# A change to a kernel

A Trainium2 kernel in raw Bass. Each change is traced through the code before it is run; then its result is given, and at the end why.

## The inputs

From the reference program:

~~~python
kernel_name = 'mk_adaln_ffn_d1_seqx_r8_42eab4'
~~~

The reference program's inputs, by name, type and shape:

~~~text
x: float32 [64, 32, 512]
cond_128: float32 [64, 128]
L0_cond_W0: float32 [128, 128]
L0_cond_b0: float32 [128]
L0_cond_W1: float32 [128, 128]
L0_cond_b1: float32 [128]
L0_cond_W2: float32 [128, 8]
L0_cond_b2: float32 [8]
L0_cond_weight: float32 [8, 32, 32, 1]
L0_cond_bias_k: float32 [8, 32]
L0_ffn_gate_w: float32 [512, 8]
L0_ffn_up_w: float32 [512, 1024]
L0_ffn_down_w: float32 [1024, 512]
L0_ffn_fc1_w: float32 [512, 256]
L0_ffn_fc2_w: float32 [256, 512]
L0_ffn_expert_w: float32 [256, 256]
L0_ffn_ln_gamma: float32 [512]
L0_ffn_ln_beta: float32 [512]
~~~

## The kernel

This version passes the check below. Parts that the changes do not touch are left out, as marked.

~~~python
import concourse.bass as bass
from concourse import mybir
from contextlib import ExitStack
def adaln_ffn_kernel(
    nc: bass.Bass,
    x: bass.AP,
    mlp: bass.AP,
    kernels: bass.AP,
    latents: bass.AP,
    experts: bass.AP,
    up_w: bass.AP,
    down_w: bass.AP,
    affine: bass.AP,
    out: bass.AP,
):
    fp32 = mybir.dt.float32
    f32r = mybir.dt.float32r
    ALU = mybir.AluOpType
    ACT = mybir.ActivationFunctionType
    AX = mybir.AxisListType
    NB, C, HID = x.shape
    D = mlp.shape[0]
    K = mlp.shape[1] - NB - 2 * D - 2
    LO, K2 = slice(0, K), 2 * K
    ONE_BITS = 0x3F800000
    INT = up_w.shape[1]
    LAT = experts.shape[0]
    NE = latents.shape[1] - LAT
    P = 128
    G = P // C
    NT = NB // G
    TB = 4
    TOK = TB * P
    NBLK = NT // TB
    HC, IC, LC = HID // P, INT // P, LAT // P
    EPS = 1e-5
    WB = 4
    UP_COLS = [(0, 1), (1, 1), (2, 2), (4, 2), (6, 2)]
    DNC = IC // 4
    UP_BANK = [m % WB for m in range(IC)]
    LAT_BANK = [0, 1]
    GATE_BANK = 2
    MIX_BANK = [3, 5, 7, 0]
    MIX0_BANK = [5, 4, 5, 4]
    x_v = x.rearrange("(n g) c h -> (g c) n h", g=G)
    out_v = out.rearrange("(n g) c h -> (g c) n h", g=G)
# ... lines 47 to 51 left out
    aggb_dram = nc.dram_tensor("aggb_dram", (NB * C,), fp32).ap()
    ctx = ExitStack()
    with ctx:
        def sb(name, shape, dt=fp32):
            return ctx.enter_context(nc.sbuf_tensor(name, shape, dt))
        def sem(name):
            return ctx.enter_context(nc.semaphore(name))
        up_hi = sb("up_hi", [P, HC, INT], f32r)
        up_lo = sb("up_lo", [P, HC, INT], f32r)
        down_hi = sb("down_hi", [P, IC, HID], f32r)
        down_lo = sb("down_lo", [P, IC, HID], f32r)
        fc1_hi = sb("fc1_hi", [P, HC, LAT], f32r)
        fc1_lo = sb("fc1_lo", [P, HC, LAT], f32r)
        q_hi = sb("q_hi", [P, LC, HID], f32r)
        q_lo = sb("q_lo", [P, LC, HID], f32r)
        h_hi = sb("h_hi", [P, HC, TOK], f32r)
        h_lo = sb("h_lo", [P, HC, TOK], f32r)
        sq_hi = sb("sq_hi", [P, IC, TOK], f32r)
        sq_lo = sb("sq_lo", [P, IC, TOK], f32r)
        lat_hi = sb("lat_hi", [P, LC, TOK], f32r)
        lat_lo = sb("lat_lo", [P, LC, TOK], f32r)
        x_cur = sb("x_cur", [P, TB, HID])
        h_full = sb("h_full", [P, 2, TOK])
        relu_sq = sb("relu_sq", [P, 2, TOK])
        y_buf = sb("y_buf", [P, 2, HID])
        late = sb("late", [P, IC * HID])
        up_raw = late[:, :].rearrange("p (k n) -> p k n", k=HC)
        down_raw = late[:, :].rearrange("p (k n) -> p k n", k=IC)
        x_beta = late[:, 0:TB * HID].rearrange("p (t n) -> p t n", t=TB)
        out_buf = late[:, TB * HID:2 * TB * HID].rearrange("p (t n) -> p t n", t=TB)
        top8 = sb("top8", [P, TB, NE])
        top2 = sb("top2", [P, TB])
        stats = sb("stats", [P, 6])
# ... lines 85 to 92 left out
        beta_b = affine_sb[:, 1, :]
        latents_sb = sb("latents_sb", [P, HC, LAT + NE])
        fc1_raw = latents_sb[:, :, 0:LAT]
        gate_raw = latents_sb[:, :, LAT:LAT + NE]
        experts_sb = sb("experts_sb", [P, LC, LAT + HID])
        expert_T = experts_sb[:, :, 0:LAT]
        fc2_raw = experts_sb[:, :, LAT:LAT + HID]
# ... lines 100 to 132 left out
        aggb_rows = sb("aggb_rows", [NB, C])
        h_sum = [h_full[:, 0, :], h_full[:, 1, :], experts_sb[:, 0, 0:TOK], experts_sb[:, 1, 0:TOK]]
        gate_rows = sb("gate_rows", [P, TB, C])
        ident = sb("ident", [P, P])
# ... lines 137 to 140 left out
        ps = ctx.enter_context(nc.psum_tensor("ps", [P, 8, TOK], fp32))
        H1 = ps[:, 4, 64:64 + NB]
        H2 = ps[:, 4, 128:128 + NB]
        LOGIT = ps[0:NB, 2, 0:K]
        ATT_T = ps[0:K2, 4, 256:256 + NB]
        ATT_P = ps[:, 3, 0:NT * K].rearrange("p (t k) -> p t k", k=K)
        WEIGHT_T = ps[:, 5, 0:K * C]
        IDLE = ps[:, 0, 0:2 * P]
        GATE = ps[:, GATE_BANK, 0:P].rearrange("p (t r) -> p t r", t=TB)
        AGGB_ROWS = ps[0:NB, 2, 0:C]
        Q = [ps[:, 6, :], ps[:, 7, :]]
        def shared(t):
            return ps[:, 4 + t % 2, :]
        def routed(t):
            return ps[:, 6 + t % 2, :]
        def last_shared(half):
            return [shared(TB - 1), ps[:, LAT_BANK[0], :]][half][:, 0:HID // 2]
        mlp_loaded = sem("mlp_loaded")
        weight_loaded = sem("weight_loaded")
        bias_loaded = sem("bias_loaded")
        experts_loaded = sem("experts_loaded")
        x_loaded = sem("x_loaded")
        up_loaded = [sem(f"up_loaded{i}") for i in range(len(UP_COLS))]
        latents_loaded = sem("latents_loaded")
        down_loaded = [sem(f"down_loaded{i}") for i in range(4)]
# ... lines 166 to 190 left out
        first_terms_ready = sem("first_terms_ready")
        first_agg_ready = sem("first_agg_ready")
        next_terms_ready = sem("next_terms_ready")
        next_agg_ready = sem("next_agg_ready")
        q_done = sem("q_done")
        q_hi_ready = sem("q_hi_ready")
        q_lo_ready = sem("q_lo_ready")
        attb_ready = sem("attb_ready")
        attb_hi_ready = sem("attb_hi_ready")
        attb_lo_ready = sem("attb_lo_ready")
        rows_done = sem("rows_done")
        rows_copied = sem("rows_copied")
        rows_stored = sem("rows_stored")
        aggb_loaded = sem("aggb_loaded")
        mix0_act = sem("mix0_act")
        mix0_dve = sem("mix0_dve")
        up_hi_ready = sem("up_hi_ready")
        up_lo_ready = sem("up_lo_ready")
        fc1_hi_ready = sem("fc1_hi_ready")
        fc1_lo_ready = sem("fc1_lo_ready")
        down_hi_ready = sem("down_hi_ready")
        down_lo_ready = sem("down_lo_ready")
        mix_ready = sem("mix_ready")
        mix_done = sem("mix_done")
        h_ready = sem("h_ready")
        h_hi_ready = sem("h_hi_ready")
        h_lo_ready = sem("h_lo_ready")
        up_done = sem("up_done")
        relu_done = sem("relu_done")
        square_done = sem("square_done")
        sq_hi_ready = sem("sq_hi_ready")
        sq_lo_ready = sem("sq_lo_ready")
        lat_done = sem("lat_done")
        lat_hi_ready = sem("lat_hi_ready")
        lat_lo_ready = sem("lat_lo_ready")
        gate_done = sem("gate_done")
        gate_copied = sem("gate_copied")
        gate_turned = sem("gate_turned")
        top8_done = sem("top8_done")
        top2_done = sem("top2_done")
        routed_done = sem("routed_done")
        scaled_done = sem("scaled_done")
        shared_done = sem("shared_done")
        y_done = sem("y_done")
        stats_done = sem("stats_done")
        mv_done = sem("mv_done")
        rstd_done = sem("rstd_done")
        gamma_done = sem("gamma_done")
        final_done = sem("final_done")
        xbeta_ready = sem("xbeta_ready")
        def wait_past(eng, semaphore, value):
            if not (isinstance(value, int) and value == 0):
                eng.wait_ge(semaphore, value)
        block = ctx.enter_context(nc.Block())
        @block.sync
        def _(sp):
            sp.dma_start(mlp_sb[:, :], mlp).then_inc(mlp_loaded, 16)
            sp.dma_start(experts_sb[:, :, :], experts_v).then_inc(experts_loaded, 16)
            def load_up(i):
                m, n = UP_COLS[i]
                cols = slice(m * P, (m + n) * P)
                sp.dma_start(up_raw[:, :, cols], up_v[:, :, cols]).then_inc(up_loaded[i], 16)
            load_up(0)
            sp.dma_start(x_cur[:, :, :], x_v[:, 0:TB, :]).then_inc(x_loaded, 16)
            for i in range(1, len(UP_COLS)):
                load_up(i)
            sp.wait_ge(rows_copied, 1)
# ... lines 258 to 267 left out
            def load_next_x(b):
                sp.wait_ge(mix_done, HC * (b + 1))
                sp.wait_ge(xbeta_ready, b + 1)
                sp.dma_start(x_cur[:, :, :], x_v[:, bass.ds((b + 1) * TB, TB), :]).then_inc(x_loaded, 16)
            def store_block(b, tiles=TB):
                for t in range(tiles):
                    sp.wait_ge(final_done, TB * b + t + 1)
                    sp.dma_start(out_v[:, bass.ds(b * TB + t, 1), :],
                                 out_buf[:, t:t + 1, :]).then_inc(stored[t], 16)
# ... lines 277 to 288 left out
        def _(pool):
# ... lines 290 to 296 left out
            pool.wait_ge(attT_copied, 1)
            for part in (0, 1):
                cols = slice(part * TOK // 2, (part + 1) * TOK // 2)
                seqs = slice(part * TOK // C // 2, (part + 1) * TOK // C // 2)
                nc.gpsimd.tensor_tensor(
                    att_bias[:, cols].rearrange("k (b o) -> k b o", o=C),
                    att_T[:, seqs].unsqueeze(2).to_broadcast([K2, TOK // C // 2, C]),
                    bias_raw.unsqueeze(1).to_broadcast([K2, TOK // C // 2, C]),
                    ALU.mult).then_inc(attb_ready, 1)
            for part in (0, 1):
                cols = slice(part * TOK // 2, (part + 1) * TOK // 2)
                pool.wait_ge(attb_hi_ready, part + 1)
                nc.gpsimd.tensor_tensor(bias_parts[LO, cols], att_bias[LO, cols], bias_parts[LO, cols].bitcast(fp32),
                                        ALU.subtract).then_inc(attb_lo_ready, 1)
# ... lines 311 to 313 left out
            def next_mix(b):
                pool.wait_ge(mix_done, HC * (b + 1))
                pool.wait_ge(xbeta_ready, b + 1)
                pool.wait_ge(next_agg_ready, b + 1)
                for g in range(G):
                    if g > 0:
                        pool.wait_ge(mix_ready, G * b + g)
                    r = slice(g * C, (g + 1) * C)
                    nc.gpsimd.tensor_copy(mix[r, :, r], agg[r, bass.ds((b + 1) * TB, TB), :]).then_inc(mix_ready, 1)
            def x_plus_beta(b):
                pool.wait_ge(x_loaded, 16 * (b + 1))
                wait_past(pool, final_done, TB * b)
                nc.gpsimd.tensor_tensor(x_beta, x_cur[:, :, :],
                                        beta_b.unsqueeze(1).to_broadcast([P, TB, HID]),
                                        ALU.add).then_inc(xbeta_ready, 1)
            def inverse_deviations(b):
                for t in range(TB):
                    pool.wait_ge(mv_done, 2 * (TB * b + t + 1))
                    nc.gpsimd.tensor_tensor(rstd[:, :], mv[:, 1:2], half[:, :], ALU.pow).then_inc(rstd_done, 1)
# ... lines 333 to 335 left out
            def pool_block(b):
                x_plus_beta(b)
                next_mix(b)
                pool.wait_ge(mix_ready, G * (b + 1))
                inverse_deviations(b)
# ... lines 341 to 346 left out
        def _(act):
# ... lines 348 to 357 left out
            nc.scalar.activation(warm[:, :], warm[:, :], ACT.Exp).then_inc(warmed, 1)
            act.wait_ge(logit_done, 1)
            act.wait_ge(max_done, 1)
            nc.scalar.activation(att_exp[:, :], LOGIT, ACT.Exp, bias=neg_max[:, :],
                                 accum_out=exp_sum[:, :]).then_inc(exp_done, 1)
            act.wait_ge(inv_done, 1)
            nc.scalar.mul(att[:, :, :], att_exp[:, :].unsqueeze(1).to_broadcast([NB, 2, K]),
                          exp_inv[:, 0:1]).then_inc(att_done, 1)
            act.wait_ge(attT_done, 1)
            nc.scalar.copy(att_T[:, :], ATT_T).then_inc(attT_copied, 1)
            def split_up(i):
                m, n = UP_COLS[i]
                cols = slice(m * P, (m + n) * P)
                act.wait_ge(up_loaded[i], 16)
                nc.scalar.copy(up_hi[:, :, cols], up_raw[:, :, cols]).then_inc(up_hi_ready, n)
            def q_high(lc):
                act.wait_ge(q_done, lc + 1)
                nc.scalar.copy(q_hi[:, lc, :], Q[lc]).then_inc(q_hi_ready, 1)
            def mix_high(b):
                for c in range(HC):
                    act.wait_ge(h_ready, HC * (b - 1) + c + 1)
                    nc.scalar.copy(h_hi[:, c, :], h_sum[c]).then_inc(h_hi_ready, 1)
            def first_mix_high(c):
                act.wait_ge(mix_done, c + 1)
                nc.scalar.copy(h_hi[:, c, :], ps[:, MIX0_BANK[c], :]).then_inc(h_hi_ready, 1)
            split_up(0)
            for half in (0, 1):
                cols = slice(half * TOK // 2, (half + 1) * TOK // 2)
                act.wait_ge(dve_const, 4)
                act.wait_ge(attb_ready, half + 1)
                nc.scalar.copy(bias_parts[:, cols], att_bias[:, cols]).then_inc(attb_hi_ready, 1)
            act.wait_ge(rows_done, 1)
            nc.scalar.copy(aggb_rows[:, :], AGGB_ROWS).then_inc(rows_copied, 1)
            act.wait_ge(first_terms_ready, 1)
            nc.scalar.copy(att_P[:, :, :], ATT_P).then_inc(attP_copied, 1)
            act.wait_ge(const_ready, 2)
            act.wait_ge(first_agg_ready, 1)
            for g in (0, 1):
                r = slice(g * C, (g + 1) * C)
                nc.scalar.copy(mix[r, :, r], agg[r, 0:TB, :]).then_inc(mix0_act, 1)
            split_up(1)
            first_mix_high(0)
            split_up(2)
            first_mix_high(1)
            first_mix_high(2)
            first_mix_high(3)
            split_up(3)
            split_up(4)
            act.wait_ge(latents_loaded, 16)
            nc.scalar.copy(fc1_hi[:, :, :], fc1_raw).then_inc(fc1_hi_ready, 1)
            def relu_square(b, m):
                act.wait_ge(up_done, IC * b + m + 1)
                wait_past(act, sq_lo_ready, IC * b + max(m - 1, 0))
                nc.scalar.activation(relu_sq[:, m % 2, :], ps[:, UP_BANK[m], :], ACT.Relu).then_inc(relu_done, 1)
                act.wait_ge(relu_done, IC * b + m + 1)
                nc.scalar.activation(relu_sq[:, m % 2, :], relu_sq[:, m % 2, :], ACT.Square).then_inc(square_done, 1)
            def latent_gate(b):
                for lc in range(LC):
                    act.wait_ge(lat_done, LC * b + lc + 1)
                    nc.scalar.copy(lat_hi[:, lc, :], ps[:, LAT_BANK[lc], :]).then_inc(lat_hi_ready, 1)
                act.wait_ge(gate_done, G * (b + 1))
                nc.scalar.copy(gate_rows[:, :, :], GATE).then_inc(gate_copied, 1)
            def scale_routed(b):
                act.wait_ge(top2_done, b + 1)
                for t in range(TB):
                    act.wait_ge(routed_done, TB * b + t + 1)
                    wait_past(act, final_done, TB * b + max(t - 1, 0))
                    nc.scalar.mul(y_buf[:, t % 2, :], routed(t), top2[:, t:t + 1]).then_inc(scaled_done, 1)
            def down_high(i):
                ks = slice(i * DNC, (i + 1) * DNC)
                act.wait_ge(down_loaded[i], 16)
                nc.scalar.copy(down_hi[:, ks, :], down_raw[:, ks, :]).then_inc(down_hi_ready, 1)
            for m in range(IC):
                relu_square(0, m)
                if m in (0, 1):
                    q_high(m)
                if m in (2, 3, 4, 5):
                    down_high(m - 2)
            latent_gate(0)
            mix_high(1)
            scale_routed(0)
            with act.Fori(1, NBLK - 1) as b:
                for m in range(IC):
                    relu_square(b, m)
                latent_gate(b)
                mix_high(b + 1)
                scale_routed(b)
            for m in range(IC):
                relu_square(NBLK - 1, m)
            latent_gate(NBLK - 1)
            scale_routed(NBLK - 1)
        @block.vector
        def _(dve):
            nc.vector.memset(idle[:, :].bitcast(mybir.dt.uint32), ONE_BITS).then_inc(dve_const, 1)
            nc.vector.memset(warm[:, :], 0.0).then_inc(dve_const, 1)
            nc.vector.memset(ones[:, :].bitcast(mybir.dt.uint32), ONE_BITS).then_inc(dve_const, 1)
            nc.vector.memset(bias_rows.bitcast(mybir.dt.uint32), 0).then_inc(dve_const, 1)
            dve.wait_ge(const_ready, 1)
            nc.vector.tensor_reduce(sel_g[:, :], ident[0:NB, 0:NB].rearrange("b (t g) -> b g t", g=G), AX.X,
                                    ALU.add).then_inc(sel_g_ready, 1)
            nc.vector.tensor_reduce(in_tile[:, :], ident[0:NB, 0:NB].rearrange("b (t g) -> b t g", g=G), AX.X,
                                    ALU.add).then_inc(sel_g_ready, 1)
            dve.wait_ge(sel_g_ready, 1)
# ... lines 461 to 478 left out
                                  ).then_inc(weightT_copied, 1)
            dve.wait_ge(weightT_copied, 1)
            dve.wait_ge(attP_done, 1)
            nc.vector.tensor_tensor(
                first_terms, weight_T[:, :, :].unsqueeze(1).to_broadcast([P, TB, C, K]),
                ATT_P[:, 0:TB, :].unsqueeze(2).to_broadcast([P, TB, C, K]), ALU.mult).then_inc(first_terms_ready, 1)
            dve.wait_ge(first_terms_ready, 1)
            nc.vector.tensor_reduce(agg[:, 0:TB, :], first_terms, AX.X, ALU.add).then_inc(first_agg_ready, 1)
            def split_up(m, n=1):
                cols = slice(m * P, (m + n) * P)
                dve.wait_ge(up_hi_ready, m + n)
                nc.vector.tensor_tensor(up_lo[:, :, cols], up_raw[:, :, cols],
                                        up_hi[:, :, cols].bitcast(fp32), ALU.subtract).then_inc(up_lo_ready, n)
            def q_low(lc):
                dve.wait_ge(q_hi_ready, lc + 1)
                nc.vector.tensor_tensor(q_lo[:, lc, :], Q[lc], q_hi[:, lc, :].bitcast(fp32),
                                        ALU.subtract).then_inc(q_lo_ready, 1)
            def mix_bias(b, c):
                dve.wait_ge(mix_done, HC * b + c + 1)
                nc.vector.tensor_tensor(h_sum[c], ps[:, MIX_BANK[c], :],
                                        agg_b[:, bass.ds(b * TOK, TOK)], ALU.add).then_inc(h_ready, 1)
            def first_mix_low(c):
                dve.wait_ge(h_hi_ready, c + 1)
                nc.vector.tensor_tensor(h_lo[:, c, :], ps[:, MIX0_BANK[c], :], h_hi[:, c, :].bitcast(fp32),
                                        ALU.subtract).then_inc(h_lo_ready, 1)
            def next_aggregate(b):
                if isinstance(b, int) and b == 0:
                    dve.wait_ge(attP_copied, 1)
                    dve.wait_ge(mix0_act, 2)
                else:
                    dve.wait_ge(mix_ready, G * b)
                nc.vector.tensor_tensor(
                    next_terms, weight_T[:, :, :].unsqueeze(1).to_broadcast([P, TB, C, K]),
                    att_P[:, bass.ds((b + 1) * TB, TB), :].unsqueeze(2).to_broadcast([P, TB, C, K]),
                    ALU.mult).then_inc(next_terms_ready, 1)
                dve.wait_ge(next_terms_ready, b + 1)
                nc.vector.tensor_reduce(agg[:, bass.ds((b + 1) * TB, TB), :], next_terms, AX.X, ALU.add).then_inc(next_agg_ready, 1)
            def mix_low(b, c):
                dve.wait_ge(h_hi_ready, HC * b + c + 1)
                nc.vector.tensor_tensor(h_lo[:, c, :], h_sum[c], h_hi[:, c, :].bitcast(fp32),
                                        ALU.subtract).then_inc(h_lo_ready, 1)
            dve.wait_ge(const_ready, 2)
            dve.wait_ge(first_agg_ready, 1)
            for g in (2, 3):
                r = slice(g * C, (g + 1) * C)
                nc.vector.tensor_copy(mix[r, :, r], agg[r, 0:TB, :]).then_inc(mix0_dve, 1)
            split_up(0)
            split_up(1)
            first_mix_low(0)
            split_up(2)
            split_up(3)
            first_mix_low(1)
            first_mix_low(2)
            first_mix_low(3)
            split_up(4, 2)
            split_up(6, 2)
            def split_square(b, m):
                dve.wait_ge(square_done, IC * b + m + 1)
                nc.vector.tensor_copy(sq_hi[:, m, :], relu_sq[:, m % 2, :]).then_inc(sq_hi_ready, 1)
                dve.wait_ge(sq_hi_ready, IC * b + m + 1)
                nc.vector.tensor_tensor(sq_lo[:, m, :], relu_sq[:, m % 2, :], sq_hi[:, m, :].bitcast(fp32),
                                        ALU.subtract).then_inc(sq_lo_ready, 1)
            def latent_low(b):
                for lc in range(LC):
                    dve.wait_ge(lat_hi_ready, LC * b + lc + 1)
                    nc.vector.tensor_tensor(lat_lo[:, lc, :], ps[:, LAT_BANK[lc], :],
                                            lat_hi[:, lc, :].bitcast(fp32), ALU.subtract).then_inc(lat_lo_ready, 1)
            def top_two(b):
                dve.wait_ge(gate_copied, b + 1)
                nc.vector.transpose(logits[:, :, :].rearrange("p t e -> p (t e)"),
                                    gate_rows[:, :, :].rearrange("p t r -> p (t r)")).then_inc(gate_turned, 1)
                dve.wait_ge(latents_loaded, 16)
                dve.wait_ge(gate_turned, b + 1)
                for t in range(TB):
                    nc.vector.max(out=top8[:, t, :], in_=logits[:, t, 0:NE]).then_inc(top8_done, 1)
                dve.wait_ge(top8_done, TB * (b + 1))
                nc.vector.tensor_tensor(top2[:, :], top8[:, :, 0], top8[:, :, 1], ALU.add).then_inc(top2_done, 1)
            def normalise(b, t):
                n = TB * b + t + 1
                y = y_buf[:, t % 2, :]
                dve.wait_ge(scaled_done, n)
# ... lines 560 to 577 left out
            def normalise_last():
# ... lines 579 to 582 left out
                dve.wait_ge(scaled_done, n)
                for i, cols in enumerate(halves):
                    dve.wait_ge(shared_done, n + i)
                    nc.vector.tensor_tensor(y[:, cols], last_shared(i), y[:, cols], ALU.add).then_inc(y_done, 1)
                    dve.wait_ge(y_done, n + i)
                    nc.vector.bn_stats(out=last_stats[:, i, :], in_=y[:, cols]).then_inc(stats_done, 1)
                dve.wait_ge(stats_done, n + 1)
                nc.vector.bn_aggr(out=mv[:, :], in_=last_stats[:, :, :]).then_inc(mv_done, 1)
                dve.wait_ge(mv_done, 2 * n - 1)
                nc.vector.tensor_scalar(mv[:, 1:2], mv[:, 1:2], EPS, None, ALU.add).then_inc(mv_done, 1)
                nc.vector.scalar_tensor_tensor(out=y, in0=y, scalar=mv[:, 0:1], in1=gamma_b,
                                               op0=ALU.subtract, op1=ALU.mult).then_inc(gamma_done, 1)
                dve.wait_ge(gamma_done, n)
                dve.wait_ge(rstd_done, n)
                dve.wait_ge(xbeta_ready, b + 1)
                dve.wait_ge(stored[t], 16 * b)
                for cols in halves:
                    nc.vector.scalar_tensor_tensor(out=out_buf[:, t, cols], in0=y[:, cols], scalar=rstd[:, :],
                                                   in1=x_beta[:, t, cols], op0=ALU.mult,
                                                   op1=ALU.add).then_inc(final_done, 1)
            def down_low(i):
                ks = slice(i * DNC, (i + 1) * DNC)
                dve.wait_ge(down_hi_ready, i + 1)
                nc.vector.tensor_tensor(down_lo[:, ks, :], down_raw[:, ks, :], down_hi[:, ks, :].bitcast(fp32),
                                        ALU.subtract).then_inc(down_lo_ready, 1)
            next_aggregate(0)
            for m in range(IC):
                split_square(0, m)
                if m in (0, 1):
                    q_low(m)
                if m in (2, 3, 4, 5):
                    down_low(m - 2)
            latent_low(0)
            dve.wait_ge(aggb_loaded, 16)
            mix_bias(1, 0)
            mix_bias(1, 1)
            top_two(0)
            mix_low(1, 0)
            mix_bias(1, 2)
            mix_low(1, 1)
            mix_bias(1, 3)
            mix_low(1, 2)
            mix_low(1, 3)
            for t in range(TB):
                normalise(0, t)
            with dve.Fori(1, NBLK - 1) as b:
                for m in range(IC):
                    split_square(b, m)
                next_aggregate(b)
                latent_low(b)
                mix_bias(b + 1, 0)
                mix_bias(b + 1, 1)
                top_two(b)
                mix_low(b + 1, 0)
                mix_bias(b + 1, 2)
                mix_low(b + 1, 1)
                mix_bias(b + 1, 3)
                mix_low(b + 1, 2)
                mix_low(b + 1, 3)
                for t in range(TB):
                    normalise(b, t)
            for m in range(IC):
                split_square(NBLK - 1, m)
            latent_low(NBLK - 1)
            top_two(NBLK - 1)
            for t in range(TB - 1):
                normalise(NBLK - 1, t)
            normalise_last()
        @block.tensor
        def _(pe):
            def stay_warm(n):
                for i in range(n):
                    nc.tensor.matmul(IDLE, idle[:, 0:P], idle[:, :], start=True, stop=True)
            def fold_expert(lc, half, m):
                cols = slice(half * HID // 2, (half + 1) * HID // 2)
                return nc.tensor.matmul(Q[lc][:, cols], expert_T[:, m, lc * P:(lc + 1) * P],
                                        fc2_raw[:, m, cols], start=(m == 0), stop=(m == LC - 1))
            pe.wait_ge(dve_const, 1)
            stay_warm(9)
            pe.wait_ge(mlp_loaded, 16)
            nc.tensor.matmul(H1, w0_sb, cond_T, start=True, stop=True).then_inc(h1_done, 1)
            stay_warm(4)
            pe.wait_ge(gelu_done, 1)
            nc.tensor.matmul(H2, w1_sb, hid1[:, :], start=True, stop=True).then_inc(h2_done, 1)
            pe.wait_ge(bias_loaded, 16)
            pe.wait_ge(dve_const, 3)
            nc.tensor.matmul(LOGIT, ones[0:1, 0:NB].bitcast(fp32), b2_sb, start=True, stop=False)
            stay_warm(4)
            pe.wait_ge(gelu_done, 2)
            nc.tensor.matmul(LOGIT, hid2[:, :], w2_sb, start=False, stop=True).then_inc(logit_done, 1)
            pe.wait_ge(weight_t_ready, 1)
            pe.wait_ge(repeat_ready, 1)
            nc.tensor.matmul(WEIGHT_T, repeat[:, :, :].rearrange("j g i -> j (g i)"),
                             weight_t[:, :, :].rearrange("i k o -> i (k o)"),
                             start=True, stop=True).then_inc(weightT_done, 1)
# ... lines 678 to 681 left out
            pe.wait_ge(att_tiles_ready, 1)
            nc.tensor.matmul(ATT_P.rearrange("p t k -> p (t k)"), sel[:, :, :].rearrange("b g i -> b (g i)"),
                             att_tiles[:, :, :].rearrange("b t k -> b (t k)"),
                             start=True, stop=True).then_inc(attP_done, 1)
            pe.wait_ge(const_ready, 1)
            pe.wait_ge(att_done, 1)
            nc.tensor.transpose(ATT_T, att[:, :, :].rearrange("b a k -> b (a k)"),
                                ident[0:NB, 0:NB]).then_inc(attT_done, 1)
            fold_expert(0, 0, 1)
            pe.wait_ge(attT_copied, 1)
            nc.tensor.matmul(AGGB_ROWS, att_T[0:K, :], bias_raw[0:K, :], start=True, stop=True).then_inc(rows_done, 1)
            fold_expert(0, 1, 0)
            fold_expert(0, 1, 1).then_inc(q_done, 1)
            fold_expert(1, 0, 0)
            def mix_chunk(b, c, bank):
                for t in range(TB):
                    last = nc.tensor.matmul(ps[:, bank, t * P:(t + 1) * P],
                                            x_cur[:, t, c * P:(c + 1) * P], mix[:, t, :], start=True, stop=True)
                last.then_inc(mix_done, 1)
            def first_mix_chunk(c):
                for t in range(TB):
                    nc.tensor.matmul(ps[:, MIX0_BANK[c], t * P:(t + 1) * P], x_cur[:, t, c * P:(c + 1) * P],
                                     mix[:, t, :], start=(t == 0), stop=False)
                if c == 0:
                    pe.wait_ge(attb_lo_ready, 2)
                nc.tensor.matmul(ps[:, MIX0_BANK[c], :], ones[:, :], bias_rows,
                                 start=False, stop=True).then_inc(mix_done, 1)
            pe.wait_ge(x_loaded, 16)
# ... lines 710 to 712 left out
            first_mix_chunk(1)
            fold_expert(1, 0, 1)
            def three_products(dst, a_hi, a_lo, b_hi, b_lo, first, last):
                nc.tensor.matmul(dst, a_hi, b_hi, start=first, stop=False)
                nc.tensor.matmul(dst, a_hi, b_lo, start=False, stop=False)
                return nc.tensor.matmul(dst, a_lo, b_hi, start=False, stop=last)
            def up_chunk(m, c):
                cols = slice(m * P, (m + 1) * P)
                return three_products(ps[:, UP_BANK[m], :], up_hi[:, c, cols], up_lo[:, c, cols],
                                      h_hi[:, c, :], h_lo[:, c, :], c == 0, c == HC - 1)
            def up_first_block():
                for c in range(HC):
                    pe.wait_ge(h_hi_ready, c + 1)
                    pe.wait_ge(h_lo_ready, c + 1)
                    for m in range(WB):
                        if c == 0:
                            pe.wait_ge(up_lo_ready, m + 1)
                        if c == 0 and m == 2:
                            pe.wait_ge(rows_copied, 1)
                        if c == 0 and m == 3:
                            pe.wait_ge(attP_copied, 1)
                        last = up_chunk(m, c)
                        if c == HC - 1:
                            last.then_inc(up_done, 1)
                    if c == 0:
                        first_mix_chunk(2)
                        pe.wait_ge(h_lo_ready, 2)
                        first_mix_chunk(3)
                        fold_expert(1, 1, 0)
                        fold_expert(1, 1, 1).then_inc(q_done, 1)
                for m in range(WB, IC):
                    pe.wait_ge(up_lo_ready, m + 1)
                    pe.wait_ge(relu_done, m - WB + 1)
                    for c in range(HC):
                        last = up_chunk(m, c)
                    last.then_inc(up_done, 1)
            def up_product(b):
                for m in range(IC):
                    if m >= WB:
                        pe.wait_ge(relu_done, IC * b + m - WB + 1)
                    for c in range(HC):
                        if m == 0:
                            pe.wait_ge(h_hi_ready, HC * b + c + 1)
                            pe.wait_ge(h_lo_ready, HC * b + c + 1)
                        last = up_chunk(m, c)
                    last.then_inc(up_done, 1)
            def latent_product(b):
                for lc in range(LC):
                    cols = slice(lc * P, (lc + 1) * P)
                    pe.wait_ge(relu_done, IC * b + WB + lc + 1)
                    for c in range(HC):
                        last = three_products(ps[:, LAT_BANK[lc], :], fc1_hi[:, c, cols], fc1_lo[:, c, cols],
                                              h_hi[:, c, :], h_lo[:, c, :], c == 0, c == HC - 1)
                    last.then_inc(lat_done, 1)
            def gate_product(b, first_block):
                pe.wait_ge(relu_done, IC * b + WB + LC + 1)
                last = [None] * G
                for c in range(HC):
                    if first_block:
                        parts = [h_hi[:, c, :].bitcast(fp32), h_lo[:, c, :].bitcast(fp32)]
                    else:
                        parts = [h_sum[c]]
                    for i, part in enumerate(parts):
                        tokens = part.rearrange("p (t q r) -> p q t r", q=G, r=C)
                        for q in range(G):
                            last[q] = nc.tensor.matmul(ps[q * C:q * C + NE, GATE_BANK, 0:P], gate_raw[:, c, :],
                                                    tokens[:, q, :, :], start=(c == 0 and i == 0),
                                                    stop=(c == HC - 1 and i == len(parts) - 1),
                                                    tile_position=(0, q * C))
                for q in range(G):
                    last[q].then_inc(gate_done, 1)
            def down_product(b, first_block=False, last_block=False):
                for t in range(TB):
                    rows = slice(t * P, (t + 1) * P)
                    wait_past(pe, y_done, TB * b + max(t - 1, 0))
                    if t == 1 and not last_block:
                        pe.wait_ge(h_ready, HC * b + 3)
                    for lc in range(LC):
                        if t == 0:
                            pe.wait_ge(lat_hi_ready, LC * b + lc + 1)
                            pe.wait_ge(lat_lo_ready, LC * b + lc + 1)
                        last = three_products(routed(t), lat_hi[:, lc, rows], lat_lo[:, lc, rows],
                                              q_hi[:, lc, :], q_lo[:, lc, :], lc == 0, lc == LC - 1)
                    last.then_inc(routed_done, 1)
                    if last_block and t == TB - 1:
                        for half in (0, 1):
                            cols = slice(half * HID // 2, (half + 1) * HID // 2)
                            for m in range(IC):
                                last = three_products(last_shared(half), sq_hi[:, m, rows], sq_lo[:, m, rows],
                                                      down_hi[:, m, cols], down_lo[:, m, cols],
                                                      m == 0, m == IC - 1)
                            last.then_inc(shared_done, 1)
                        continue
                    for m in range(IC):
                        if t == 0:
                            if first_block and m % DNC == 0:
                                pe.wait_ge(down_lo_ready, m // DNC + 1)
                            pe.wait_ge(sq_lo_ready, IC * b + m + 1)
                        last = three_products(shared(t), sq_hi[:, m, rows], sq_lo[:, m, rows],
                                              down_hi[:, m, :], down_lo[:, m, :], m == 0, m == IC - 1)
                    last.then_inc(shared_done, 1)
            def block_of(b, first_block=False, last_block=False):
                if first_block:
                    up_first_block()
                    pe.wait_ge(fc1_lo_ready, 1)
                else:
                    up_product(b)
                latent_product(b)
                gate_product(b, first_block)
                if not last_block:
                    pe.wait_ge(x_loaded, 16 * (b + 2))
                    pe.wait_ge(mix_ready, G * (b + 1))
                    pe.wait_ge(relu_done, IC * (b + 1))
                    mix_chunk(b + 1, 0, MIX_BANK[0])
                    if first_block:
                        pe.wait_ge(h_lo_ready, HC - 1)
                    else:
                        pe.wait_ge(y_done, TB * b)
                    mix_chunk(b + 1, 1, MIX_BANK[1])
                    if first_block:
                        pe.wait_ge(q_lo_ready, LC)
                    mix_chunk(b + 1, 2, MIX_BANK[2])
                    pe.wait_ge(lat_lo_ready, LC * b + 1)
                    mix_chunk(b + 1, 3, MIX_BANK[3])
                down_product(b, first_block, last_block)
            block_of(0, first_block=True)
            with pe.Fori(1, NBLK - 1) as b:
                block_of(b)
            block_of(NBLK - 1, last_block=True)
_OUTS = [((64, 32, 512), 'float32')]
def kernel(x, cond_128, L0_cond_W0, L0_cond_b0, L0_cond_W1, L0_cond_b1, L0_cond_W2, L0_cond_b2, L0_cond_weight,
           L0_cond_bias_k, L0_ffn_gate_w, L0_ffn_up_w, L0_ffn_down_w, L0_ffn_fc1_w, L0_ffn_fc2_w,
           L0_ffn_expert_w, L0_ffn_ln_gamma, L0_ffn_ln_beta):
    import numpy as _np
# ... lines 847 to 871 left out
    for name, value in ins.items():
        v = _np.ascontiguousarray(value)
        arrays[f"in_{name}_dram"] = v
        args.append(nc.dram_tensor(f"in_{name}_dram", v.shape, _mybir.dt.from_np(v.dtype), kind="ExternalInput").ap())
    for i, (shape, dtype) in enumerate(_OUTS):
        dt = _mybir.dt.from_np(_np.dtype(dtype))
        args.append(nc.dram_tensor(f"out_{i}_dram", shape, dt, kind="ExternalOutput").ap())
    adaln_ffn_kernel(nc, *args)
    r = _run(nc, [arrays], core_ids=[0])
    got = tuple(r.results[0][f"out_{i}_dram"] for i in range(len(_OUTS)))
    return got[0]
~~~

## The check

Each version is built for the chip and then run in the instruction-level simulator with its race detector on. The run must end, and the outputs must be finite and agree with the reference within bounds. A version can fail by a data race, a semaphore race, a deadlock, NaN or inf, wrong values, a read of memory that it has not written, or a refusal by the build. The simulator fills memory that was never written with NaN and refuses most reads of bytes that still belong to an earlier tile.

## Change 1, to the kernel above

~~~diff
--- before.py
+++ after.py
@@ -213,6 +213,7 @@
         mix_ready = sem("mix_ready")
         mix_done = sem("mix_done")
         h_ready = sem("h_ready")
+        h_kept = sem("h_kept")
         h_hi_ready = sem("h_hi_ready")
         h_lo_ready = sem("h_lo_ready")
         up_done = sem("up_done")
@@ -380,6 +381,9 @@
             def first_mix_high(c):
                 act.wait_ge(mix_done, c + 1)
                 nc.scalar.copy(h_hi[:, c, :], ps[:, MIX0_BANK[c], :]).then_inc(h_hi_ready, 1)
+            def keep_first_mix(c):
+                act.wait_ge(h_lo_ready, c + 1)
+                nc.scalar.copy(h_sum[c], ps[:, MIX0_BANK[c], :]).then_inc(h_kept, 1)
             split_up(0)
             for half in (0, 1):
                 cols = slice(half * TOK // 2, (half + 1) * TOK // 2)
@@ -399,10 +403,15 @@
             first_mix_high(0)
             split_up(2)
             first_mix_high(1)
+            keep_first_mix(0)
+            split_up(3)
+            keep_first_mix(1)
+            split_up(4)
             first_mix_high(2)
             first_mix_high(3)
-            split_up(3)
-            split_up(4)
+            act.wait_ge(q_done, LC)
+            keep_first_mix(2)
+            keep_first_mix(3)
             act.wait_ge(latents_loaded, 16)
             nc.scalar.copy(fc1_hi[:, :, :], fc1_raw).then_inc(fc1_hi_ready, 1)
             def relu_square(b, m):
@@ -429,10 +438,10 @@
                 nc.scalar.copy(down_hi[:, ks, :], down_raw[:, ks, :]).then_inc(down_hi_ready, 1)
             for m in range(IC):
                 relu_square(0, m)
-                if m in (0, 1):
-                    q_high(m)
-                if m in (2, 3, 4, 5):
-                    down_high(m - 2)
+                if m < 4:
+                    down_high(m)
+                if m in (4, 5):
+                    q_high(m - 4)
             latent_gate(0)
             mix_high(1)
             scale_routed(0)
@@ -501,7 +510,7 @@
                 dve.wait_ge(h_hi_ready, c + 1)
                 nc.vector.tensor_tensor(h_lo[:, c, :], ps[:, MIX0_BANK[c], :], h_hi[:, c, :].bitcast(fp32),
                                         ALU.subtract).then_inc(h_lo_ready, 1)
-            def next_aggregate(b):
+            def spread_aggregate(b):
                 if isinstance(b, int) and b == 0:
                     dve.wait_ge(attP_copied, 1)
                     dve.wait_ge(mix0_act, 2)
@@ -511,6 +520,7 @@
                     next_terms, weight_T[:, :, :].unsqueeze(1).to_broadcast([P, TB, C, K]),
                     att_P[:, bass.ds((b + 1) * TB, TB), :].unsqueeze(2).to_broadcast([P, TB, C, K]),
                     ALU.mult).then_inc(next_terms_ready, 1)
+            def sum_aggregate(b):
                 dve.wait_ge(next_terms_ready, b + 1)
                 nc.vector.tensor_reduce(agg[:, bass.ds((b + 1) * TB, TB), :], next_terms, AX.X, ALU.add).then_inc(next_agg_ready, 1)
             def mix_low(b, c):
@@ -528,10 +538,10 @@
             split_up(2)
             split_up(3)
             first_mix_low(1)
+            split_up(4, 2)
+            split_up(6, 2)
             first_mix_low(2)
             first_mix_low(3)
-            split_up(4, 2)
-            split_up(6, 2)
             def split_square(b, m):
                 dve.wait_ge(square_done, IC * b + m + 1)
                 nc.vector.tensor_copy(sq_hi[:, m, :], relu_sq[:, m % 2, :]).then_inc(sq_hi_ready, 1)
@@ -605,13 +615,14 @@
                 dve.wait_ge(down_hi_ready, i + 1)
                 nc.vector.tensor_tensor(down_lo[:, ks, :], down_raw[:, ks, :], down_hi[:, ks, :].bitcast(fp32),
                                         ALU.subtract).then_inc(down_lo_ready, 1)
-            next_aggregate(0)
+            spread_aggregate(0)
+            sum_aggregate(0)
             for m in range(IC):
                 split_square(0, m)
-                if m in (0, 1):
-                    q_low(m)
-                if m in (2, 3, 4, 5):
-                    down_low(m - 2)
+                if m < 4:
+                    down_low(m)
+                if m in (4, 5):
+                    q_low(m - 4)
             latent_low(0)
             dve.wait_ge(aggb_loaded, 16)
             mix_bias(1, 0)
@@ -628,7 +639,10 @@
             with dve.Fori(1, NBLK - 1) as b:
                 for m in range(IC):
                     split_square(b, m)
-                next_aggregate(b)
+                    if m == 3:
+                        spread_aggregate(b)
+                    if m == 4:
+                        sum_aggregate(b)
                 latent_low(b)
                 mix_bias(b + 1, 0)
                 mix_bias(b + 1, 1)
@@ -735,8 +749,10 @@
                         if c == HC - 1:
                             last.then_inc(up_done, 1)
                     if c == 0:
+                        pe.wait_ge(h_kept, 1)
                         first_mix_chunk(2)
                         pe.wait_ge(h_lo_ready, 2)
+                        pe.wait_ge(h_kept, 2)
                         first_mix_chunk(3)
                         fold_expert(1, 1, 0)
                         fold_expert(1, 1, 1).then_inc(q_done, 1)
@@ -764,21 +780,16 @@
                         last = three_products(ps[:, LAT_BANK[lc], :], fc1_hi[:, c, cols], fc1_lo[:, c, cols],
                                               h_hi[:, c, :], h_lo[:, c, :], c == 0, c == HC - 1)
                     last.then_inc(lat_done, 1)
-            def gate_product(b, first_block):
+            def gate_product(b):
                 pe.wait_ge(relu_done, IC * b + WB + LC + 1)
+                pe.wait_ge(h_kept, HC)
                 last = [None] * G
                 for c in range(HC):
-                    if first_block:
-                        parts = [h_hi[:, c, :].bitcast(fp32), h_lo[:, c, :].bitcast(fp32)]
-                    else:
-                        parts = [h_sum[c]]
-                    for i, part in enumerate(parts):
-                        tokens = part.rearrange("p (t q r) -> p q t r", q=G, r=C)
-                        for q in range(G):
-                            last[q] = nc.tensor.matmul(ps[q * C:q * C + NE, GATE_BANK, 0:P], gate_raw[:, c, :],
-                                                    tokens[:, q, :, :], start=(c == 0 and i == 0),
-                                                    stop=(c == HC - 1 and i == len(parts) - 1),
-                                                    tile_position=(0, q * C))
+                    tokens = h_sum[c].rearrange("p (t q r) -> p q t r", q=G, r=C)
+                    for q in range(G):
+                        last[q] = nc.tensor.matmul(ps[q * C:q * C + NE, GATE_BANK, 0:P], gate_raw[:, c, :],
+                                                   tokens[:, q, :, :], start=(c == 0), stop=(c == HC - 1),
+                                                   tile_position=(0, q * C))
                 for q in range(G):
                     last[q].then_inc(gate_done, 1)
             def down_product(b, first_block=False, last_block=False):
@@ -818,7 +829,7 @@
                 else:
                     up_product(b)
                 latent_product(b)
-                gate_product(b, first_block)
+                gate_product(b)
                 if not last_block:
                     pe.wait_ge(x_loaded, 16 * (b + 2))
                     pe.wait_ge(mix_ready, G * (b + 1))
~~~

### Trace

1. Hunks in order.
- New semaphore `h_kept`.
- ACT: `keep_first_mix(c)` copies bank `MIX0_BANK[c]` into `h_sum[c]` (`h_full`, or `experts_sb` for c = 2, 3).
- ACT prologue: `split_up(3)`, `split_up(4)` move ahead of `first_mix_high(2)`; four keeps added, plus a `q_done` wait.
- ACT block 0: `down_high` at m = 0..3, `q_high` at m = 4, 5.
- DVE: `next_aggregate` split into `spread_aggregate` and `sum_aggregate`; `split_up(4, 2)` and `(6, 2)` move ahead of `first_mix_low(2)`; `down_low`/`q_low` moved to match; in the loop the aggregate halves go after m = 3 and m = 4.
- PE: `h_kept` waits before `first_mix_chunk(2)` and `(3)`; `gate_product` always reads fp32 `h_sum[c]` after `h_kept >= HC`; its argument is dropped at the one call.

2. Sizes: HID = 512, P = 128, so HC = 4. C = 32, G = 4. `h_sum` has four entries and Q has two, with LC = 2. `UP_COLS` covers eight chunks, IC = 8. `h_kept` reaches 4 and is never incremented again, so `pe.wait_ge(h_kept, HC)` in later blocks is met at once.

3. Does the ACT prologue stall? ACT runs `split_up(0)`, `(1)`, high(0), `split_up(2)`: `up_hi_ready` is 1 + 1 + 2 = 4. high(1) needs `mix_done` 2, from PE's `first_mix_chunk(1)`, ahead of `up_first_block`. keep(0) needs `h_lo_ready` 1: DVE has done splits 0 and 1 (needing `up_hi_ready` 2) and low(0) (needing `h_hi_ready` 1). All were issued before. keep(1) needs `h_lo_ready` 2: DVE `split_up(2)`, `split_up(3)` need `up_hi_ready` 3 and 4, already reached, and low(1) needs `h_hi_ready` 2. This closes without ACT's `split_up(3)`.

4. Next, ACT `split_up(3)` and `(4)` bring `up_hi_ready` to 6 and 8. DVE's `split_up(4, 2)` waits 6 and `(6, 2)` waits 8; both come before low(2). ACT high(2) needs `mix_done` 3. PE gets there after c = 0 with `up_lo_ready` 4 (DVE `split_up(3)`), `rows_copied`, `attP_copied`, and `h_kept` 1. Chunk 3 needs `h_lo_ready` 2 and `h_kept` 2, both independent of highs 2 and 3. No cycle there.

5. Can `act.wait_ge(q_done, LC)` block? `q_done` 1 comes from `fold_expert(0, 1, 1)`, and 2 from `fold_expert(1, 1, 1)`, right after chunk 3. PE requires nothing from ACT's keep(2) before that. PE's c = 2 and 3 need `h_hi_ready` 3, 4 and `h_lo_ready` 3, 4, whose ACT halves precede the `q_done` wait. keep(2) and keep(3) need `h_lo_ready` 3 and 4 from DVE, which follows only up splits and highs. Finite.

6. PSUM bank reuse: `MIX0_BANK = [5, 4, 5, 4]`. keep(0) reads bank 5 after DVE's low(0) completed; PE rewrites bank 5 in chunk 2 only after `h_kept` 1. keep(1) reads bank 4 after low(1); chunk 3 waits `h_kept` 2. During those reads PE may write banks 0 to 3 or bank 7. During keep(2) on bank 5, DVE may read bank 4 in low(3), and PE is on up banks 0 to 3. During keep(3) on bank 4, low(3) has completed. The next writer of bank 5 is `mix_chunk(1, 1)` and of bank 4 is `shared(0)`, both behind the gate's `h_kept >= 4`. No two engines meet in one bank.

7. `h_sum[2]` and `h_sum[3]` cover `experts_sb[:, lc, 0:512]`, holding `expert_T` and part of `fc2_raw`. Could a fold still read them? The last fold's completion is `q_done` 2, and the Trainium skill's TensorE page states that matmuls complete in program order, so all earlier folds are finished. This overwrite is ordered.

8. Gate reads against the next write: `mix_bias(1, c)` writes `h_sum[c]` after `mix_done` 5 + c. Those matmuls come after the gate's on PE, so gate reads are finished. The ACT copy is before them too, through `h_kept`. `mix_high(1)` reads after `h_ready`. The only question left is aliasing of `h_full` with setup tensors: lines 100 to 132 are left out, so no claim is made. `bias_rows`, read by chunks 2 and 3 after keep(0), is one such unseen placement.

9. Gate values: block 0's bank already holds the mix plus the bias product, so the fp32 copy equals what hi plus lo approximated. The operand shape is that of the steady blocks, `[P, 512]` rearranged to 128 columns per q. Flags start at c = 0 and stop at c = 3, once per 32-partition column tile. Each q's first matmul clears only its own quadrant. Legal and no less precise.

10. Block 0 order on ACT and DVE. m = 0: relu, square, `down_high(0)`; DVE `split_square(0, 0)`, `down_low(0)` with `down_hi_ready` 1. m = 3: `relu_square(0, 3)` needs `sq_lo_ready` 2, from split 1, which follows `down_low(0)`, whose high half is already issued. m = 4: needs `sq_lo_ready` 3; then `q_high(0)`, and DVE `q_low(0)` waits `q_hi_ready` 1. m = 5: needs `sq_lo_ready` 4, then `q_high(1)`. m = 7 needs 6: split 5 follows `q_low(0)`, satisfied by m = 4. PE's up chunks 4 to 7 need `relu_done` 1 to 4 only. Down loads sit in lines 258 to 267, partly unseen; the printed up splits all finish before this point, so a wait on them would be met.

11. Do Q banks survive longer? Q lies in banks 6 and 7. PE's first later write is `mix_chunk(1, 2)` to bank 7, after `q_lo_ready` 2; `routed(0)` on bank 6 comes later still. The wait is unchanged.

12. Aggregates in the loop, b = 1: after split 3, spread waits `mix_ready` 4, produced by `next_mix(0)` before PE's `mix_chunk(1, ·)`, hence long reached. `next_terms_ready` becomes 2 and sum waits 2. Middle b: b + 1 again; last loop trip the same. Sum gives `next_agg_ready` b + 1, which Pool needs. `agg` rows of tile group b + 1 are not read until that count.

13. Where is `next_terms`? Unseen. Could the earlier position overwrite something live? `relu_sq` is unlikely: in block 0 ACT's first Relu was never ordered against the multiply. `h_full` is unlikely: gate(b) reads it unordered with the old position. If it shares `y_buf` or `lat_lo`, the old readers precede split 3 of block b, since `up_done` 8b + 4 lies after PE's `down_product(b - 1)`, and DVE's normalise is covered by split 3's own `dve.wait_ge(sq_hi_ready, IC * b + m + 1)`, a wait on a later DVE instruction. New writers come after sum. Neither breaks.

14. Weighing: no printed wait lacks a producer, and no count changes meaning. The riskiest new access is ACT's write over `experts_sb` in keep(2), closed by `act.wait_ge(q_done, LC)`; the bank 5 reuse is closed by `pe.wait_ge(h_kept, 1)`. The remaining risk is aliasing in omitted lines. The forecast is a pass.

Verdict before the run: it passes the check (chance of passing: 86 in 100).

### Result

The version passed the check. It also gave the right result on a Trainium2 chip.

## Why change 1 passed

A near version failed with a data race:

~~~text
PsumBankConflict: PSUM bank conflict (core 0): Activation READ(ps) and the earlier DVE READ(ps) both use PSUM bank 5, partitions 0-31, and nothing orders them: the earlier instruction is DVE instruction #20 and engine Activation is only synchronized with DVE instructions through #17.
Prior Instruction I-611 : DVE TensorTensor wait:S[h_hi_ready]>=1 out=[dt.float32r@h_lo_set:[[2048, 128], [1, 512]]] in=[dt.float32@ps_set+2560:[[4096, 128], [1, 512]], dt.float32@h_hi_set:[[2048, 128], [1, 512]]] op=AluOpType.subtract  update:S[h_lo_ready]++1
[cut]
~~~

From that version to this one:

~~~diff
--- before.py
+++ after.py
@@ -383,4 +383,5 @@
                 nc.scalar.copy(h_hi[:, c, :], ps[:, MIX0_BANK[c], :]).then_inc(h_hi_ready, 1)
             def keep_first_mix(c):
+                act.wait_ge(h_lo_ready, c + 1)
                 nc.scalar.copy(h_sum[c], ps[:, MIX0_BANK[c], :]).then_inc(h_kept, 1)
             split_up(0)
@@ -404,6 +405,6 @@
             first_mix_high(1)
             keep_first_mix(0)
+            split_up(3)
             keep_first_mix(1)
-            split_up(3)
             split_up(4)
             first_mix_high(2)
~~~

The easiest place to break is `keep_first_mix(0)`. ACT copies bank 5 (`MIX0_BANK[0]`) while DVE's `first_mix_low(0)` may still be reading the same bank. The line that keeps it right is `act.wait_ge(h_lo_ready, c + 1)`.

The near version lacked that line. Its message names an Activation READ of `ps` in bank 5 and the earlier DVE TensorTensor I-611, which waits `h_hi_ready>=1`, reads `ps` at element 2560 (5 × 512) and increments `h_lo_ready`. That is `first_mix_low(0)`. The printed part of the message does not show the ACT instruction, but the code leaves only `keep_first_mix(0)`. `first_mix_high(0)` comes before the DVE read through `h_hi_ready`. `first_mix_high(2)` waits for `mix_done` 3, which PE gives only after its own wait for `h_lo_ready` 1. The added wait orders the remaining pair. The diff also moves `split_up(3)`, but that call stays after `keep_first_mix(0)` in both versions and does not touch this pair.

The deciding rule is that two engines may not use one PSUM bank and partition quadrant at once, reads against reads included. Both the message and the Trainium skill's PSUM page state it.

Other reuses are closed too. PE's `pe.wait_ge(h_kept, 1)` and `pe.wait_ge(h_kept, 2)` hold back rewrites of banks 5 and 4. `act.wait_ge(q_done, LC)` precedes the overwrite of `experts_sb`, and in-order matmul completion covers the earlier folds. `pe.wait_ge(h_kept, HC)` puts all four copies before the gate.

The trace in hindsight. The forecast was right. Step 6 decided it, with steps 3 and 7. Two statements are false. Step 6: "During those reads PE may write banks 0 to 3 or bank 7". After `h_kept` 1, `first_mix_chunk(2)` may also write bank 5 while `keep_first_mix(1)` reads bank 4, which is harmless. Step 10: "PE's up chunks 4 to 7 need `relu_done` 1 to 4 only". They also wait `up_lo_ready` 5 to 8, supplied by the DVE splits queued before block 0's squares. Steps 8, 10 and 13 leaned on left-out lines, and step 13 guessed the placement of `next_terms`. The pass settles for this run that neither aliasing nor the down-load order broke the kernel.

To carry over. When a second copy out of a PSUM bank is added on another engine, check that it waits for the other engine's last read of that bank, as well as for the write, because two reads can collide as well.
